# A change to a kernel

A Trainium2 kernel in Tile for eight cores. Each change is traced through the code before it is run; then its result is given, and at the end why.

## The inputs

From the reference program:

~~~python
kernel_name = 'mk_adaln_d1_jaxref_r8_443441'
~~~

The reference program's inputs, by name, type and shape, before any split over the cores:

~~~text
L0_attn_hidden_states: bfloat16 [8, 512, 128]
L0_attn_Wq: bfloat16 [128, 1024]
L0_attn_Wk: bfloat16 [128, 1024]
L0_attn_Wv: bfloat16 [128, 1024]
L0_attn_Wo: bfloat16 [1024, 128]
L0_attn_rel_bias: bfloat16 [32, 16]
L0_ffn_Wg: bfloat16 [8, 128]
L0_ffn_W1: bfloat16 [8, 352, 128]
L0_ffn_W2: bfloat16 [8, 352, 128]
L0_ffn_W3: bfloat16 [8, 128, 352]
L0_c: bfloat16 [8, 128]
L0_wmod: bfloat16 [128, 768]
~~~

## The kernel

This version passes the check below. Lines that stand in the diff are not repeated here, as marked.

~~~python
import numpy as np
from concourse import mybir
import concourse.bass as bass
F = mybir.dt.float32
FR = mybir.dt.float32r
BF = mybir.dt.bfloat16
U32 = mybir.dt.uint32
A = mybir.AluOpType
AF = mybir.ActivationFunctionType
AX = mybir.AxisListType
S, D, H, DK, E, HID = 512, 128, 16, 64, 8, 352
NB, MAXD = 32, 128
SHIFT = 20.0
NEARW = 308
GL = 435
def input_shard_spec():
    ax = ("core_a", "core_b", "hbm")
    return {"L0_attn_hidden_states": (ax, None, None), "L0_c": (ax, None)}
def _bucket(rp):
    rp = np.asarray(rp)
    nb = NB // 2
    ret = (rp > 0).astype(np.int32) * nb
    a = np.abs(rp)
    me = nb // 2
    f = np.maximum(a, 1).astype(np.float32)
    large = me + (np.log(f / np.float32(me)) / np.float32(np.log(MAXD / me)) * np.float32(nb - me)).astype(np.int32)
    large = np.minimum(large, nb - 1)
    return ret + np.where(a < me, a, large)
def _consts():
    n = np.arange(GL)
    oh = np.zeros((NB, GL), np.float32)
    oh[_bucket(217 - n), n] += 1.0
    oh[15] -= 1.0
    dl = np.zeros((NB, 128), np.float32)
    dl[31] += 1.0
    dl[15] -= 1.0
    rel = np.concatenate([oh, dl], 1)
    sel = np.zeros((E, E, 128), np.float32)
    for e in range(E):
        sel[e, e] = 1.0
    return rel, sel.reshape(E, E * 128), np.eye(128, dtype=np.float32)
def low_cols(j):
    return max(0, 128 * j - 90)
def near_end(j):
    return min(S, 128 * j + 218)
def kernel(tc, ins, outs):
    nc = tc.nc
    rel_np, sel_np, eye_np = _consts()
    rel_d = nc.inline_tensor(rel_np, name="c_rel")
    sel_d = nc.inline_tensor(sel_np, name="c_sel")
    eye_d = nc.inline_tensor(eye_np, name="c_eye")
    gscr = nc.dram_tensor("g_scratch", [H, GL], F)
    x_in, c_in = ins["L0_attn_hidden_states"], ins["L0_c"]
    PE, ACT, DVE, POOL = (
        mybir.EngineType.PE,
        mybir.EngineType.Activation,
        mybir.EngineType.DVE,
        mybir.EngineType.Pool,
# ... lines 59 to 70 stand in the diff
        nc.sync.dma_start(eye[:], eye_d[:, :])
        wmod_b = sb.tile([128, 768], BF, name="wmod_b")
        nc.scalar.dma_start(wmod_b[:], ins["L0_wmod"][:, :])
        wq = sb.tile([128, 1024], BF, name="wq")
        nc.sync.dma_start(wq[:], ins["L0_attn_Wq"][:, :])
        wkk = sb.tile([128, 1024], BF, name="wkk")
        nc.sync.dma_start(wkk[:], ins["L0_attn_Wk"][:, :])
        wv = sb.tile([128, 1024], BF, name="wv")
        nc.sync.dma_start(wv[:], ins["L0_attn_Wv"][:, :])
        relc = sb.tile([NB, GL + 128], F, name="relc")
        nc.gpsimd.dma_start(relc[:], rel_d[:, :])
        rb_b = sb.tile([NB, H], BF, name="rb_b")
        nc.gpsimd.dma_start(rb_b[:], ins["L0_attn_rel_bias"][:, :])
        shiftc = sb.tile([128, 1], F, name="shiftc")
# ... lines 85 to 94 stand in the diff
        ot = sb.tile([128, 8, S], FR, name="ot")
        x2 = sb.tile([128, 4, 128], F, name="x2")
        def layernorm(src, tag):
            st = wk.tile([128, 4, 6], F, name="st")
            mv = wk.tile([128, 4, 2], F, name="mv")
            for c in range(4):
                nc.vector.bn_stats(st[:, c, :], src[:, c, :])
                nc.vector.bn_aggr(mv[:, c, :], st[:, c, :])
            rs = wk.tile([128, 4], F, name="rs")
            nc.scalar.activation(rs[:], mv[:, :, 1], AF.Ln, bias=epsc[:, 0:1])
            rstd = wk.tile([128, 4], F, name="rstd")
            nc.scalar.activation(rstd[:], rs[:], AF.Exp, scale=-0.5)
            xh = wk.tile([128, 4, 128], F, name="xh")
            for c in range(4):
                nc.vector.tensor_scalar(xh[:, c, :], src[:, c, :], mv[:, c, 0:1], rstd[:, c : c + 1], op0=A.subtract, op1=A.mult)
            return xh
        xh = layernorm(x_b, "1")
        cf = wk.tile([128, 1], F, name="cf")
        nc.vector.tensor_copy(cf[:], c_b[:])
        e1 = wk.tile([128, 1], F, name="e1")
        ab = wk.tile([128, 1], F, name="ab")
        nc.vector.scalar_tensor_tensor(ab[:], cf[:], -1.0, cf[:], op0=A.mult, op1=A.max)
        nc.scalar.activation(e1[:], ab[:], AF.Exp, scale=-1.0)
        num = wk.tile([128, 1], F, name="num")
        ge = wk.tile([128, 1], F, name="ge")
        nc.vector.tensor_scalar(ge[:], cf[:], 0.0, None, op0=A.is_ge)
        om = wk.tile([128, 1], F, name="om")
        nc.vector.tensor_scalar(om[:], e1[:], -1.0, 1.0, op0=A.mult, op1=A.add)
        nc.vector.scalar_tensor_tensor(num[:], om[:], ge[:, 0:1], e1[:], op0=A.mult, op1=A.add)
        den = wk.tile([128, 1], F, name="den")
        nc.vector.tensor_scalar(den[:], e1[:], 1.0, None, op0=A.add)
        rden = wk.tile([128, 1], F, name="rden")
        nc.vector.reciprocal(rden[:], den[:])
        sc_ = wk.tile([128, 1], F, name="sc_")
# ... lines 129 to 150 stand in the diff
        )
        hh = sb.tile([128, S], BF, name="hh")
        hl = sb.tile([128, S], BF, name="hl")
        hhr = sb.tile([128, S], BF, name="hhr")
        hlr = sb.tile([128, S], BF, name="hlr")
# ... lines 156 to 165 stand in the diff
        nc.sync.dma_start(gscr[:, :], gsb[:])
# ... lines 167 to 174 stand in the diff
        gn_ = wk.tile([128, 2, 128], F, name="gn_")
        nc.vector.tensor_scalar(gn_[:], gpv, -1.0, 0.25, op0=A.mult, op1=A.max)
        ga_ = wk.tile([128, 2, 128], F, name="ga_")
        nc.vector.tensor_tensor(ga_[:], gn_[:], gpv, op=A.max)
        nc.vector.scalar_tensor_tensor(gB[:], sg2[:], -1.0, ga_[:], op0=A.add, op1=A.mult)
        def load_eb(i):
            t = ebp.tile([128, 2, NEARW], F, name="eb")
# ... lines 182 to 443 stand in the diff
~~~

## The check

Each version is built for the chip and then run in the instruction-level simulator with its race detector on. The run must end, and the outputs must be finite and agree with the reference within bounds. A version can fail by a data race, a semaphore race, a deadlock, NaN or inf, wrong values, a read of memory that it has not written, or a refusal by the build. The simulator fills memory that was never written with NaN and refuses most reads of bytes that still belong to an earlier tile. Tile gives a tile its slot at its first write; tiles of one tag take their slots in the order in which the code first writes them, while other ready work may be reordered; a deadlock over slots is found when the kernel is built. The race detector takes semaphore waits and drains, with what follows from them, as order. Queue order serves between TensorE's matmuls and transposes, except in the row-tile case below; on another engine it does not order a compute instruction's write after an earlier compute instruction's read, whatever the distance. It also counts as data races, when nothing orders them, two engines on one PSUM bank and 32-partition quadrant, reads included; two matmuls from different row tiles of one tiling mode into one bank and quadrant; and two Pool instructions in which different Q7 cores both read or both write the same 16 partitions, the cores being counted from each operand's start partition. A wait on an engine's compute instruction covers its earlier compute instructions. Most reads of SBUF or PSUM bytes last written under another tensor's name are refused, padding included.

## Change 1, to the kernel above

~~~diff
--- before.py
+++ after.py
@@ -59,12 +59,12 @@
     )
     with tc.sbuf_pool(name="sb", bufs=1) as sb, tc.sbuf_pool(name="wk", bufs=1) as wk, tc.sbuf_pool(
         name="nz", bufs=2
-    ) as nz, tc.sbuf_pool(name="fw", bufs=3) as fw, tc.psum_pool(
+    ) as nz, tc.sbuf_pool(name="fw", bufs=5) as fw, tc.psum_pool(
         name="ps", bufs=1
-    ) as ps, tc.sbuf_pool(name="ebp", bufs=3) as ebp, tc.sbuf_pool(name="pp", bufs=6) as pp:
+    ) as ps, tc.sbuf_pool(name="ebp", bufs=4) as ebp, tc.sbuf_pool(name="pp", bufs=5) as pp:
         nc.scalar.preload_act_table_set("natural_log_exp_and_others")
         x_b = sb.tile([128, 4, 128], BF, name="x_b")
-        nc.sync.dma_start(x_b[:], x_in[0].rearrange("(p c) d -> p c d", c=4))
+        nc.sync.dma_start(x_b[:].rearrange("p (h c) d -> p h c d", h=2), x_in[0].rearrange("(h p c) d -> p h c d", h=2, c=2))
         c_b = sb.tile([128, 1], BF, name="c_b")
         nc.scalar.dma_start(c_b[:], c_in[0:1, :].rearrange("o d -> d o"))
         eye = sb.tile([128, 128], F, name="eye")
@@ -85,10 +85,12 @@
         nc.vector.memset(shiftc[:], -SHIFT)
         epsc = sb.tile([128, 1], F, name="epsc")
         nc.vector.memset(epsc[:], 1e-5)
+        nhalf = sb.tile([128, 2], F, name="nhalf")
+        nc.vector.memset(nhalf[:], -0.5)
         vt = sb.tile([128, 4, 8, 3, 64], FR, name="vt")
         nc.gpsimd.memset(vt[:, :, :, 1, :].bitcast(F), 1.0)
-        iot = sb.tile([128, 4, E], F, name="iot")
-        nc.gpsimd.iota(iot[:], pattern=[[0, 4], [1, E]], base=0, channel_multiplier=0, allow_small_or_imprecise_dtypes=True)
+        iot = sb.tile([128, 2, E], F, name="iot")
+        nc.gpsimd.iota(iot[:], pattern=[[0, 2], [1, E]], base=0, channel_multiplier=0, allow_small_or_imprecise_dtypes=True)
         modv = sb.tile([128, 4], F, name="modv")
         gB = sb.tile([128, 2, 128], F, name="gB")
         clow = sb.tile([128, H], F, name="clow")
@@ -129,22 +131,29 @@
         nc.vector.tensor_mul(sc_[:], num[:], rden[:])
         sc = wk.tile([128, 1], F, name="sc")
         nc.vector.tensor_mul(sc[:], sc_[:], cf[:])
-        scB = wk.tile([128, 128], F, name="scB")
-        nc.vector.tensor_copy(scB[:], sc[:, 0:1].to_broadcast([128, 128]))
-        wmod = sb.tile([128, 768], F, name="wmod")
-        nc.gpsimd.tensor_copy(wmod[:], wmod_b[:])
+        scp = wk.tile([128, 3], BF, name="scp")
+        nc.vector.tensor_copy(scp[:, 0:1], sc[:])
+        scr1 = wk.tile([128, 1], F, name="scr1")
+        nc.vector.tensor_tensor(scr1[:], sc[:], scp[:, 0:1], op=A.subtract)
+        nc.vector.tensor_copy(scp[:, 1:2], scr1[:])
+        scr2 = wk.tile([128, 1], F, name="scr2")
+        nc.vector.tensor_tensor(scr2[:], scr1[:], scp[:, 1:2], op=A.subtract)
+        nc.vector.tensor_copy(scp[:, 2:3], scr2[:])
         mp = ps.tile([128, 512], F, name="mp", tag="m")
         for n, i in enumerate((0, 1, 3, 4)):
-            nc.tensor.matmul(mp[:, n : n + 1], wmod[:, i * 128 : (i + 1) * 128], sc[:], start=True, stop=True)
+            for k in range(3):
+                nc.tensor.matmul(
+                    mp[:, n : n + 1], wmod_b[:, i * 128 : (i + 1) * 128], scp[:, k : k + 1], start=(k == 0), stop=(k == 2)
+                )
         nc.vector.tensor_copy(modv[:], mp[:, 0:4])
         nc.vector.tensor_scalar(modv[:, 1:4:2], modv[:, 1:4:2], 1.0, None, op0=A.add)
-        hT = ps.tile([128, S], F, name="hT", tag="ao")
+        hT = ps.tile([128, S], F, name="hT", tag="g", bufs=3)
         for c in range(4):
             nc.tensor.transpose(hT[:, c * 128 : (c + 1) * 128], xh[:, c, :], eye[:])
         h32 = wk.tile([128, S], F, name="h32")
         nc.scalar.activation(
-            h32[:].rearrange("d (p c) -> d c p", c=4),
-            hT[:].rearrange("d (c p) -> d c p", c=4),
+            h32[:].rearrange("d (h p c) -> d h c p", h=2, c=2),
+            hT[:].rearrange("d (h c p) -> d h c p", h=2, c=2),
             AF.Identity,
             bias=modv[:, 0:1],
             scale=modv[:, 1:2],
@@ -156,10 +165,10 @@
         nc.vector.tensor_copy(hh[:], h32[:])
         nc.vector.tensor_tensor(hl[:], h32[:], hh[:], op=A.subtract)
         nc.scalar.copy(hhr[:], hh[:, ::-1])
-        nc.gpsimd.tensor_copy(hlr[:], hl[:, ::-1])
+        nc.vector.tensor_copy(hlr[:], hl[:, ::-1])
         rb = wk.tile([NB, H], F, name="rb")
         nc.gpsimd.tensor_copy(rb[:], rb_b[:])
-        gps = ps.tile([H, GL], F, name="gps", tag="ao")
+        gps = ps.tile([H, GL], F, name="gps", tag="g", bufs=3)
         nc.tensor.matmul(gps[:], rb[:], relc[:, 0:GL], start=True, stop=True)
         gsb = wk.tile([H, GL], F, name="gsb")
         nc.scalar.activation(gsb[:], gps[:], AF.Exp)
@@ -167,8 +176,18 @@
         mp2 = ps.tile([128, 512], F, name="mp2", tag="m")
         nc.tensor.matmul(mp2[:, 256:272], relc[:, GL : GL + 128], rb[:], start=True, stop=True)
         nc.vector.tensor_scalar(clow[:], mp2[:, 256:272], -SHIFT, None, op0=A.add)
+        scB = wk.tile([128, 3, 128], BF, name="scB")
+        for k in range(3):
+            nc.vector.tensor_copy(scB[:, k, :], scp[:, k : k + 1].to_broadcast([128, 128]))
         for n, i in enumerate((2, 5)):
-            nc.tensor.matmul(mp2[:, n * 128 : n * 128 + 128], scB[:], wmod[:, i * 128 : (i + 1) * 128], start=True, stop=True)
+            for k in range(3):
+                nc.tensor.matmul(
+                    mp2[:, n * 128 : n * 128 + 128],
+                    scB[:, k, :],
+                    wmod_b[:, i * 128 : (i + 1) * 128],
+                    start=(k == 0),
+                    stop=(k == 2),
+                )
         gpv = mp2[:, 0:256].rearrange("p (n d) -> p n d", n=2)
         sg2 = wk.tile([128, 2, 128], F, name="sg2")
         nc.vector.tensor_scalar(sg2[:], gpv, 0.0, 2.0, op0=A.is_ge, op1=A.mult)
@@ -182,262 +201,357 @@
             g0 = gscr[2 * i : 2 * i + 2, :]
             nc.sync.dma_start(t[:], bass.AP(tensor=g0.tensor, offset=g0.offset, ap=[[1, 128], [GL, 2], [1, NEARW]]))
             return t
-        ebs = {0: load_eb(0), 1: load_eb(1)}
+        ebs = {(0, 0): load_eb(0), (0, 1): load_eb(1)}
         wo_b = sb.tile([128, 8, 128], BF, name="wo_b")
         nc.sync.dma_start(wo_b[:], ins["L0_attn_Wo"].rearrange("(c p) d -> p c d", p=128))
         selr_f = sb.tile([E, E, 128], F, name="selr_f")
         nc.sync.dma_start(selr_f[:], sel_d.rearrange("a (b c) -> a b c", b=E))
         wg_b = sb.tile([E, 128], BF, name="wg_b")
         nc.sync.dma_start(wg_b[:], ins["L0_ffn_Wg"][:, :])
-        w3b = sb.tile([128, E, HID], BF, name="w3b")
-        nc.sync.dma_start(w3b[:], ins["L0_ffn_W3"].rearrange("e d h -> d e h"))
+        w3t = sb.tile([128, 3, E, 128], BF, name="w3t")
         w1t = sb.tile([128, E * HID], BF, name="w1t")
         w2t = sb.tile([128, E * HID], BF, name="w2t")
         nc.sync.dma_start_transpose(w1t[:], ins["L0_ffn_W1"].rearrange("e h d -> (e h) d"))
         nc.sync.dma_start_transpose(w2t[:], ins["L0_ffn_W2"].rearrange("e h d -> (e h) d"))
+        for u, h0 in enumerate((0, 128, 256)):
+            hs = min(128, HID - h0)
+            nc.sync.dma_start_transpose(
+                w3t[0:hs, u, :, :].rearrange("h e d -> h (e d)"),
+                ins["L0_ffn_W3"].rearrange("e d h -> (e d) h")[:, h0 : h0 + hs],
+            )
         wo_r = sb.tile([128, 8, 128], FR, name="wo_r")
         nc.gpsimd.tensor_copy(wo_r[:], wo_b[:])
         selr = sb.tile([E, E, 128], BF, name="selr")
-        eyeb = sb.tile([128, 128], BF, name="eyeb")
-        nc.gpsimd.tensor_copy(eyeb[:], eye[:])
+        wgf = wk.tile([E, 128], F, name="wgf")
+        nc.gpsimd.tensor_copy(wgf[:], wg_b[:])
         nc.gpsimd.tensor_copy(selr[:], selr_f[:])
         qk_hi = sb.tile([128, 8, 2, S], BF, name="qk_hi")
         qk_lo = sb.tile([128, 8, 2, S], BF, name="qk_lo")
-        tags = ["sp", "sp", "pv"]
-        nproj = [0]
-        def ptile():
-            t = tags[nproj[0] % 3]
-            nproj[0] += 1
-            return ps.tile([128, 2, S], F, name="prj", tag=t, bufs=2 if t == "sp" else 1)
-        with tc.manual_schedule(engines={PE}):
-            def proj_qk(i):
-                pj = ptile()
-                for m, (w, hs_) in enumerate(((wq, (hh, hl)), (wkk, (hhr, hlr)))):
-                    for n in range(2):
-                        nc.tensor.matmul(pj[:, m, :], w[:, i * 128 : (i + 1) * 128], hs_[n][:], start=(n == 0), stop=(n == 1))
-                nc.scalar.copy(qk_hi[:, i, :, :], pj[:])
-                nc.vector.tensor_tensor(qk_lo[:, i, :, :], pj[:], qk_hi[:, i, :, :], op=A.subtract)
-            def proj_v(j):
-                pj = ptile()
-                rev = slice((3 - j) * 128, (4 - j) * 128)
-                for half in range(2):
-                    for n, src in enumerate((hhr, hlr)):
+        NQ = S // 2
+        def gtile(shape, name, dt=F):
+            return ps.tile(shape, dt, name=name, tag="g", bufs=3)
+        def proj_qk(i):
+            for m, (w, hs_) in enumerate(((wq, (hh, hl)), (wkk, (hhr, hlr)))):
+                pj = gtile([128, S], "prj")
+                for n in range(2):
+                    nc.tensor.matmul(pj[:], w[:, i * 128 : (i + 1) * 128], hs_[n][:], start=(n == 0), stop=(n == 1))
+                nc.scalar.copy(qk_hi[:, i, m, :], pj[:])
+                nc.vector.tensor_tensor(qk_lo[:, i, m, :], pj[:], qk_hi[:, i, m, :], op=A.subtract)
+        def proj_v(j, half):
+            pj = gtile([128, S], "prv")
+            rev = slice((3 - j) * 128, (4 - j) * 128)
+            for n, src in enumerate((hhr, hlr)):
+                nc.tensor.matmul(pj[:], src[:, rev], wv[:, half * 512 : (half + 1) * 512], start=(n == 0), stop=(n == 1))
+            srcv = pj[:].rearrange("p (h u d) -> p h u d", u=2, d=64)
+            dst = vt[:, j, half * 4 : half * 4 + 4, 0:3:2, :]
+            if j % 2:
+                nc.vector.tensor_copy(dst, srcv)
+            else:
+                nc.scalar.copy(dst, srcv)
+        Ps, pvt, ozt = {}, {}, {}
+        JU = {0: ((0, 1), (2, 3)), 1: ((1, 2), (3, 0))}
+        def scores(s, u):
+            h, i = s
+            q0 = h * NQ
+            sp = ps.tile([128, 2, 2, NQ], F, name="sp", tag="sp", bufs=2)
+            P = pp.tile([128, 2, 2, NQ], FR, name="P")
+            for g, j in enumerate(JU[h][u]):
+                for n, (kk, qq) in enumerate(((qk_hi, qk_hi), (qk_lo, qk_hi), (qk_hi, qk_lo))):
+                    for a in range(2):
+                        r = slice(a * 64, a * 64 + 64)
                         nc.tensor.matmul(
-                            pj[:, half, :], src[:, rev], wv[:, half * 512 : (half + 1) * 512], start=(n == 0), stop=(n == 1)
+                            sp[:, a, g, :],
+                            kk[r, i, 1, (3 - j) * 128 : (4 - j) * 128],
+                            qq[r, i, 0, q0 : q0 + NQ],
+                            start=(n == 0 and g == 0),
+                            stop=(n == 2),
+                            skip_group_check=True,
                         )
-                src = pj[:].rearrange("p a (h u d) -> p (a h) u d", u=2, d=64)
-                if j % 2:
-                    nc.vector.tensor_copy(vt[:, j, :, 0:3:2, :], src)
-                else:
-                    nc.scalar.copy(vt[:, j, :, 0:3:2, :], src)
-            proj_qk(0)
-            for j in range(4):
-                proj_v(j)
-            for i in range(1, 8):
-                proj_qk(i)
-        Ps = {}
-        pvt = {}
-        ozt = {}
-        def scores(i, j):
-            sp = ps.tile([128, 2, S], F, name="sp", tag="sp", bufs=2)
-            hi, lo = qk_hi, qk_lo
-            for n, (kk, qq) in enumerate(((hi, hi), (lo, hi), (hi, lo))):
-                for a in range(2):
-                    r = slice(a * 64, a * 64 + 64)
-                    nc.tensor.matmul(
-                        sp[:, a, :],
-                        kk[r, i, 1, (3 - j) * 128 : (4 - j) * 128],
-                        qq[r, i, 0, :],
-                        start=(n == 0),
-                        stop=(n == 2),
+            if (h, u) == (1, 0):
+                nc.scalar.activation(P[:], sp[:], AF.Exp, bias=shiftc[:, 0:1], scale=0.25)
+            for g, j in enumerate(JU[h][u]):
+                lc = min(max(low_cols(j) - q0, 0), NQ)
+                ne = min(max(near_end(j) - q0, 0), NQ)
+                if (h, u) != (1, 0):
+                    for a in range(2):
+                        if lc:
+                            nc.scalar.activation(
+                                P[:, a, g, 0:lc],
+                                sp[:, a, g, 0:lc],
+                                AF.Exp,
+                                bias=clow[:, 2 * i + a : 2 * i + a + 1],
+                                scale=0.25,
+                            )
+                    if lc < NQ:
+                        nc.scalar.activation(
+                            P[:, :, g, lc:NQ], sp[:, :, g, lc:NQ], AF.Exp, bias=shiftc[:, 0:1], scale=0.25
+                        )
+                if ne > lc:
+                    m0 = q0 + lc - 128 * j + 90
+                    eng = nc.vector if (h, j) in ((0, 1), (1, 3)) else nc.gpsimd
+                    eng.tensor_tensor(
+                        P[:, :, g, lc:ne], P[:, :, g, lc:ne].bitcast(F), ebs[s][:, :, m0 : m0 + ne - lc], op=A.mult
                     )
-            P = pp.tile([128, 2, S], FR, name="P")
-            lc, ne = low_cols(j), near_end(j)
-            if lc:
-                for a in range(2):
-                    nc.scalar.activation(
-                        P[:, a, 0:lc], sp[:, a, 0:lc], AF.Exp, bias=clow[:, 2 * i + a : 2 * i + a + 1], scale=0.25
-                    )
-            nc.scalar.activation(P[:, :, lc:S], sp[:, :, lc:S], AF.Exp, bias=shiftc[:, 0:1], scale=0.25)
-            m0 = lc - 128 * j + 90
-            eng = nc.vector if j in (0, 3) else nc.gpsimd
-            eng.tensor_tensor(
-                P[:, :, lc:ne], P[:, :, lc:ne].bitcast(F), ebs[i][:, :, m0 : m0 + ne - lc], op=A.mult
-            )
-            Ps[i, j] = P
-        def pv(i, j):
-            if j == 0:
-                pvt[i] = ps.tile([128, 2, S], F, name="pv", tag="pv", bufs=1)
-            P = Ps.pop((i, j))
+            Ps[s, u] = P
+        def pv(s):
+            h, i = s
+            t = ps.tile([128, 2, NQ], F, name="pv", tag="m")
+            for u in range(2):
+                P = Ps.pop((s, u))
+                for g, j in enumerate(JU[h][u]):
+                    for a in range(2):
+                        nc.tensor.matmul(
+                            t[:, a, :],
+                            vt[:, j, i, a : a + 2, :].rearrange("p u d -> p (u d)"),
+                            P[:, a, g, :],
+                            start=(u == 0 and g == 0 and a == 0),
+                            stop=(u == 1 and g == 1),
+                            skip_group_check=True,
+                        )
+            pvt[s] = t
+        def evac(s):
+            t = pvt.pop(s)
+            oz = nz.tile([128, NQ], F, name="oz")
+            lnz = nz.tile([128, NQ], F, name="lnz")
             for a in range(2):
-                nc.tensor.matmul(pvt[i][:, a, :], vt[:, j, i, a : a + 2, :].rearrange("p u d -> p (u d)"), P[:, a, :], start=(j == 0), stop=(j == 3))
-            if j == 3:
-                oz = nz.tile([128, S], F, name="oz")
-                lnz = nz.tile([128, S], F, name="lnz")
-                for a in range(2):
-                    o, z = a * 64, 64 - a * 64
-                    nc.scalar.activation(lnz[o : o + 64, :], pvt[i][z : z + 64, a, :], AF.Ln)
-                    nc.vector.tensor_copy(oz[o : o + 64, :], pvt[i][o : o + 64, a, :])
-                ozt[i] = (oz, lnz)
-        def norm(i):
-            oz, rz = ozt.pop(i)
+                o, z = a * 64, 64 - a * 64
+                nc.scalar.activation(lnz[o : o + 64, :], t[z : z + 64, a, :], AF.Ln)
+                nc.vector.tensor_copy(oz[o : o + 64, :], t[o : o + 64, a, :])
+            ozt[s] = (oz, lnz)
+        def norm(s):
+            h, i = s
+            oz, rz = ozt.pop(s)
             nc.scalar.activation(rz[:], rz[:], AF.Exp, scale=-1.0)
             nc.vector.tensor_tensor(
-                ot[:, i, :].rearrange("k (c p) -> k p c", c=4),
-                oz[:].rearrange("k (p c) -> k p c", c=4),
-                rz[:].rearrange("k (p c) -> k p c", c=4),
+                ot[:, i, h * NQ : (h + 1) * NQ].rearrange("k (c p) -> k p c", c=2),
+                oz[:].rearrange("k (p c) -> k p c", c=2),
+                rz[:].rearrange("k (p c) -> k p c", c=2),
                 op=A.mult,
             )
-        ao = ps.tile([128, 4, 128], F, name="ao", tag="ao")
-        def wo_mm(i):
-            for c in range(4):
+        aos = {}
+        def wo_mm(h):
+            ao = gtile([128, 2, 128], "ao")
+            for i in range(8):
+                for c in range(2):
+                    nc.tensor.matmul(
+                        ao[:, c, :],
+                        ot[:, i, h * NQ + c * 128 : h * NQ + (c + 1) * 128],
+                        wo_r[:, i, :],
+                        start=(i == 0 and c == 0),
+                        stop=(i == 7),
+                        skip_group_check=True,
+                    )
+            aos[h] = ao
+        h2f = sb.tile([128, S], F, name="h2f")
+        h2b = sb.tile([128, S], BF, name="h2b")
+        wT = sb.tile([E, S], BF, name="wT")
+        wgT = wk.tile([128, E], F, name="wgT")
+        def wg_prep():
+            t = gtile([128, E], "wgp")
+            nc.tensor.transpose(t[:], wgf[:], eye[0:E, 0:E])
+            nc.vector.tensor_copy(wgT[:], t[:])
+        xh2s, h2ps, scss, wts = {}, {}, {}, {}
+        def ln2_a(h):
+            ao = aos.pop(h)
+            cs = slice(2 * h, 2 * h + 2)
+            tmp = nz.tile([128, 2, 128], F, name="tmp")
+            nc.vector.tensor_tensor(tmp[:], ao[:], gB[:, 0:1, :].to_broadcast([128, 2, 128]), op=A.mult)
+            nc.vector.tensor_tensor(x2[:, cs, :], tmp[:], x_b[:, cs, :], op=A.add)
+            st = nz.tile([128, 2, 6], F, name="st2")
+            mv = nz.tile([128, 2, 2], F, name="mv2")
+            for c in range(2):
+                nc.vector.bn_stats(st[:, c, :], x2[:, 2 * h + c, :])
+                nc.vector.bn_aggr(mv[:, c, :], st[:, c, :])
+            rs = nz.tile([128, 2], F, name="rs2")
+            nc.vector.tensor_scalar(rs[:], mv[:, :, 1], 1e-5, None, op0=A.add)
+            rstd = nz.tile([128, 2], F, name="rstd2")
+            nc.gpsimd.tensor_tensor(rstd[:], rs[:], nhalf[:], op=A.pow)
+            xh2 = nz.tile([128, 2, 128], F, name="xh2")
+            for c in range(2):
+                nc.vector.tensor_scalar(
+                    xh2[:, c, :], x2[:, 2 * h + c, :], mv[:, c, 0:1], rstd[:, c : c + 1], op0=A.subtract, op1=A.mult
+                )
+            xh2s[h] = xh2
+        def ln2_b(h):
+            xh2 = xh2s.pop(h)
+            t = gtile([128, NQ], "hT2")
+            for c in range(2):
+                nc.tensor.transpose(t[:, c * 128 : (c + 1) * 128], xh2[:, c, :], eye[:])
+            hs_ = slice(h * NQ, (h + 1) * NQ)
+            nc.vector.tensor_scalar(h2f[:, hs_], t[:], modv[:, 3:4], modv[:, 2:3], op0=A.mult, op1=A.add)
+            nc.vector.tensor_copy(h2b[:, hs_], h2f[:, hs_])
+        def router_a(h):
+            t = gtile([128, 2, E], "scp2")
+            for c in range(2):
                 nc.tensor.matmul(
-                    ao[:, c, :],
-                    ot[:, i, c * 128 : (c + 1) * 128],
-                    wo_r[:, i, :],
-                    start=(i == 0 and c == 0),
-                    stop=(i == 7),
-                    skip_group_check=True,
+                    t[:, c, :], h2f[:, h * NQ + c * 128 : h * NQ + (c + 1) * 128], wgT[:], start=True, stop=True
                 )
-        w3t = sb.tile([128, 24, 128], BF, name="w3t")
-        chunks = [(e, h0, min(128, HID - h0)) for e in range(E) for h0 in (0, 128, 256)]
-        def w3_group(g):
-            tp = ps.tile([128, 8, 128], BF, name="tp", tag="m")
-            for u in range(8):
-                e, h0, hs = chunks[g * 8 + u]
-                nc.tensor.transpose(tp[0:hs, u, :], w3b[:, e, h0 : h0 + hs], eyeb[:])
-            for u in range(8):
-                e, h0, hs = chunks[g * 8 + u]
-                nc.vector.tensor_copy(w3t[0:hs, g * 8 + u, :], tp[0:hs, u, :])
-        LAG = 2
-        with tc.manual_schedule(engines={PE, ACT, DVE}):
-            batches = [(i, h) for i in range(8) for h in range(2)]
-            for b in range(16 + LAG):
-                if b < 16:
-                    i, h = batches[b]
-                    if h == 0 and i + 2 < 8:
-                        ebs[i + 2] = load_eb(i + 2)
-                    scores(i, 2 * h)
-                    scores(i, 2 * h + 1)
-                if b >= LAG:
-                    i, h = batches[b - LAG]
-                    pv(i, 2 * h)
-                    pv(i, 2 * h + 1)
-                    if h == 0 and i >= 1:
-                        norm(i - 1)
-                    if h == 1 and i >= 1:
-                        wo_mm(i - 1)
-                    if h == 1 and i in (3, 4, 5):
-                        w3_group(i - 3)
-            norm(7)
-            wo_mm(7)
-        dums = wk.tile([128, 1], F, name="dums")
-        nc.scalar.activation(dums[:], epsc[:], AF.Silu)
-        tmp = wk.tile([128, 4, 128], F, name="tmp", tag="tt")
-        nc.vector.tensor_tensor(tmp[:], ao[:], gB[:, 0:1, :].to_broadcast([128, 4, 128]), op=A.mult)
-        nc.vector.tensor_tensor(x2[:], tmp[:], x_b[:], op=A.add)
-        xh2 = layernorm(x2, "2")
-        hT2 = ps.tile([128, S], F, name="hT2", tag="m")
-        for c in range(4):
-            nc.tensor.transpose(hT2[:, c * 128 : (c + 1) * 128], xh2[:, c, :], eye[:])
-        h2f = sb.tile([128, S], F, name="h2f")
-        nc.scalar.activation(h2f[:], hT2[:], AF.Identity, bias=modv[:, 2:3], scale=modv[:, 3:4])
-        h2b = sb.tile([128, S], BF, name="h2b")
-        nc.vector.tensor_copy(h2b[:], h2f[:])
-        rt = ps.tile([128, 512], F, name="rt", tag="ao")
-        wgf = wk.tile([E, 128], F, name="wgf")
-        nc.gpsimd.tensor_copy(wgf[:], wg_b[:])
-        nc.tensor.transpose(rt[:, 64 : 64 + E], wgf[:], eye[0:E, 0:E])
-        wgT = wk.tile([128, E], F, name="wgT")
-        nc.vector.tensor_copy(wgT[:], rt[:, 64 : 64 + E])
-        scp = rt[:, 0:32].rearrange("p (c e) -> p c e", c=4)
-        for c in range(4):
-            nc.tensor.matmul(scp[:, c, :], h2f[:, c * 128 : (c + 1) * 128], wgT[:], start=True, stop=True)
-        scs = wk.tile([128, 4, E], F, name="scs")
-        nc.vector.tensor_copy(scs[:], scp)
-        m8 = wk.tile([128, 4, 8], F, name="m8")
-        i8 = wk.tile([128, 4, 8], U32, name="i8")
-        for c in range(4):
-            nc.vector.max(m8[:, c, :], scs[:, c, :])
-            nc.vector.max_index(i8[:, c, :], m8[:, c, :], scs[:, c, :])
-        idf = wk.tile([128, 4, 2], F, name="idf")
-        nc.vector.tensor_copy(idf[:], i8[:, :, 0:2])
-        mk0 = wk.tile([128, 4, E], F, name="mk0")
-        mk1 = wk.tile([128, 4, E], F, name="mk1")
-        nc.vector.tensor_tensor(mk0[:], iot[:], idf[:, :, 0:1].to_broadcast([128, 4, E]), op=A.is_equal)
-        nc.vector.tensor_tensor(mk1[:], iot[:], idf[:, :, 1:2].to_broadcast([128, 4, E]), op=A.is_equal)
-        mk = wk.tile([128, 4, E], F, name="mk")
-        nc.vector.tensor_tensor(mk[:], mk0[:], mk1[:], op=A.add)
-        wt = wk.tile([128, 4, E], F, name="wt")
-        nc.vector.tensor_tensor(wt[:], mk[:], scs[:], op=A.mult)
-        wtp = ps.tile([E, S], F, name="wtp", tag="m")
-        for c in range(4):
-            nc.tensor.transpose(wtp[:, c * 128 : (c + 1) * 128], wt[:, c, :], eye[:])
-        wT = sb.tile([E, S], BF, name="wT")
-        nc.vector.tensor_copy(wT[:], wtp[:])
-        y = ps.tile([128, 4, 128], F, name="y", tag="ao")
-        gus, xws, acts = {}, {}, {}
-        def gate(ci):
-            e, h0, hs = chunks[ci]
+            scs = nz.tile([128, 2, E], F, name="scs")
+            nc.vector.tensor_copy(scs[:], t[:])
+            m8 = nz.tile([128, 2, 8], F, name="m8")
+            i8 = nz.tile([128, 2, 8], U32, name="i8")
+            for c in range(2):
+                nc.vector.max(m8[:, c, :], scs[:, c, :])
+                nc.vector.max_index(i8[:, c, :], m8[:, c, :], scs[:, c, :])
+            idf = nz.tile([128, 2, 2], F, name="idf")
+            nc.vector.tensor_copy(idf[:], i8[:, :, 0:2])
+            mk0 = nz.tile([128, 2, E], F, name="mk0")
+            mk1 = nz.tile([128, 2, E], F, name="mk1")
+            nc.vector.tensor_tensor(mk0[:], iot[:], idf[:, :, 0:1].to_broadcast([128, 2, E]), op=A.is_equal)
+            nc.vector.tensor_tensor(mk1[:], iot[:], idf[:, :, 1:2].to_broadcast([128, 2, E]), op=A.is_equal)
+            mk = nz.tile([128, 2, E], F, name="mk")
+            nc.vector.tensor_tensor(mk[:], mk0[:], mk1[:], op=A.add)
+            wt = nz.tile([128, 2, E], F, name="wt")
+            nc.vector.tensor_tensor(wt[:], mk[:], scs[:], op=A.mult)
+            wts[h] = wt
+        def router_b(h):
+            wt = wts.pop(h)
+            t = gtile([E, NQ], "wtp")
+            for c in range(2):
+                nc.tensor.transpose(t[:, c * 128 : (c + 1) * 128], wt[:, c, :], eye[:])
+            nc.vector.tensor_copy(wT[:, h * NQ : (h + 1) * NQ], t[:])
+        chunks = [(e, u, h0, min(128, HID - h0)) for e in range(E) for u, h0 in enumerate((0, 128, 256))]
+        gus, sgs, xws, acts, ys = {}, {}, {}, {}, {}
+        def gate(h, ci):
+            e, u, h0, hs = chunks[ci]
             col = e * HID + h0
-            t = tags[ci % 3]
-            gu = ps.tile([128, 2, S], F, name="gu", tag=t, bufs=2 if t == "sp" else 1)
-            nc.tensor.matmul(gu[0:hs, 0, :], w1t[:, col : col + hs], h2b[:], start=True, stop=True)
-            sg = fw.tile([128, S], BF, name="sg")
-            nc.scalar.activation(sg[0:hs, :], gu[0:hs, 0, :], AF.Silu)
-            gus[ci] = (gu, sg)
-        def wbx(e):
-            wb = ps.tile([128, S], F, name="wb", tag="m")
-            nc.tensor.matmul(wb[:], selr[:, e, :], wT[:], start=True, stop=True)
-            wbs = fw.tile([128, S], BF, name="wbs")
+            if ci % 2 == 0:
+                gus[h, ci // 2] = ps.tile([128, 2, 2, NQ], F, name="gu", tag="sp", bufs=2)
+            gu = gus[h, ci // 2]
+            nc.tensor.matmul(
+                gu[0:hs, 0, ci % 2, :],
+                w1t[:, col : col + hs],
+                h2b[:, h * NQ : (h + 1) * NQ],
+                start=(ci % 2 == 0),
+                stop=True,
+                skip_group_check=True,
+            )
+            sg = fw.tile([128, NQ], BF, name="sg")
+            nc.scalar.activation(sg[0:hs, :], gu[0:hs, 0, ci % 2, :], AF.Silu)
+            sgs[h, ci] = sg
+        def wbx(h, e):
+            wb = gtile([128, NQ], "wb")
+            nc.tensor.matmul(wb[:], selr[:, e, :], wT[:, h * NQ : (h + 1) * NQ], start=True, stop=True)
+            wbs = fw.tile([128, NQ], BF, name="wbs")
             nc.scalar.copy(wbs[:], wb[:])
-            xw = fw.tile([128, S], BF, name="xw")
-            nc.gpsimd.tensor_tensor(xw[:], wbs[:], h2b[:], op=A.mult)
-            xws[e] = xw
-        def upm(ci):
-            e, h0, hs = chunks[ci]
+            xw = fw.tile([128, NQ], BF, name="xw")
+            nc.gpsimd.tensor_tensor(xw[:], wbs[:], h2b[:, h * NQ : (h + 1) * NQ], op=A.mult)
+            xws[h, e] = xw
+        def upm(h, ci):
+            e, u, h0, hs = chunks[ci]
             col = e * HID + h0
-            gu, sg = gus.pop(ci)
-            nc.tensor.matmul(gu[0:hs, 1, :], w2t[:, col : col + hs], xws[e][:], start=True, stop=True)
-            act = fw.tile([128, S], BF, name="act")
-            nc.vector.tensor_tensor(act[0:hs, :], gu[0:hs, 1, :], sg[0:hs, :], op=A.mult)
-            acts[ci] = act
-        def ymm(ci):
-            e, h0, hs = chunks[ci]
-            act = acts.pop(ci)
-            for c in range(4):
+            gu, sg = gus[h, ci // 2], sgs.pop((h, ci))
+            nc.tensor.matmul(
+                gu[0:hs, 1, ci % 2, :],
+                w2t[:, col : col + hs],
+                xws[h, e][:],
+                start=(ci % 2 == 0),
+                stop=True,
+                skip_group_check=True,
+            )
+            act = fw.tile([128, NQ], BF, name="act")
+            nc.vector.tensor_tensor(act[0:hs, :], gu[0:hs, 1, ci % 2, :], sg[0:hs, :], op=A.mult)
+            acts[h, ci] = act
+        def ymm(h, ci):
+            e, u, h0, hs = chunks[ci]
+            if ci == 0:
+                ys[h] = ps.tile([128, 2, 128], F, name="y", tag="m")
+            act = acts.pop((h, ci))
+            for c in range(2):
                 nc.tensor.matmul(
-                    y[:, c, :],
+                    ys[h][:, c, :],
                     act[0:hs, c * 128 : (c + 1) * 128],
-                    w3t[0:hs, ci, :],
+                    w3t[0:hs, u, e, :],
                     start=(ci == 0 and c == 0),
                     stop=(ci == 23),
                     skip_group_check=True,
                 )
-        with tc.manual_schedule(engines={PE, ACT, DVE, POOL}):
-            gate(0)
-            gate(1)
-            wbx(0)
-            wbx(1)
-            for ci in range(24):
-                if ci % 3 == 0 and ci and ci // 3 + 1 < E:
-                    wbx(ci // 3 + 1)
-                if ci + 2 < 24:
-                    gate(ci + 2)
-                upm(ci)
-                if ci >= 2:
-                    ymm(ci - 2)
-            ymm(22)
-            ymm(23)
-        t2 = wk.tile([128, 4, 128], F, name="t2", tag="tt")
-        nc.vector.tensor_tensor(t2[:], y[:], gB[:, 1:2, :].to_broadcast([128, 4, 128]), op=A.mult)
-        mine = sb.tile([128, 4, 128], BF, name="mine")
-        nc.vector.tensor_tensor(mine[:], t2[:], x2[:], op=A.add)
-        every = sb.tile([128, 8, 512], BF, name="every")
-        with tc.collective(replica_groups=[list(range(8))], shared_outs=[every[:]], sems=1) as cc:
-            (recv,) = cc.sems
-            cc.remote_dma_broadcast_einops(
-                every[:], mine[:].rearrange("p c d -> p (c d)"), remote_sem=recv, repeat="R p f -> S p R f"
+        mine = sb.tile([128, 2, 2, 128], BF, name="mine")
+        def ffn_step(h, k):
+            if k == 0:
+                gate(h, 0)
+                gate(h, 1)
+                wbx(h, 0)
+                wbx(h, 1)
+            if k % 3 == 0 and k and k // 3 + 1 < E:
+                wbx(h, k // 3 + 1)
+            if k + 2 < 24:
+                gate(h, k + 2)
+            if k < 24:
+                upm(h, k)
+            if k >= 2:
+                ymm(h, k - 2)
+        def finish_half(h):
+            y = ys.pop(h)
+            t2 = nz.tile([128, 2, 128], F, name="t2")
+            nc.vector.tensor_tensor(t2[:], y[:], gB[:, 1:2, :].to_broadcast([128, 2, 128]), op=A.mult)
+            nc.vector.tensor_tensor(mine[:, h, :, :], t2[:], x2[:, 2 * h : 2 * h + 2, :], op=A.add)
+        every = [sb.tile([128, 8, 256], BF, name=f"every{h}") for h in range(2)]
+        def exchange(h):
+            with tc.collective(replica_groups=[list(range(8))], shared_outs=[every[h][:]], sems=1) as cc:
+                (recv,) = cc.sems
+                cc.remote_dma_broadcast_einops(
+                    every[h][:],
+                    mine[:, h, :, :].rearrange("p c d -> p (c d)"),
+                    remote_sem=recv,
+                    repeat="R p f -> S p R f",
+                )
+                cc.wait_inc(recv, 16, acquire=[every[h][:]])
+            nc.sync.dma_start(
+                outs[0][:, h * NQ : (h + 1) * NQ, :].rearrange("r (p c) d -> p r (c d)", c=2), every[h][:]
             )
-            cc.wait_inc(recv, 16, acquire=[every[:]])
-        nc.sync.dma_start(outs[0].rearrange("r (p c) d -> p r (c d)", c=4), every[:])
+        SL = [(h, i) for h in range(2) for i in range(8)]
+        with tc.manual_schedule(engines={PE, ACT}):
+            proj_qk(0)
+            proj_qk(1)
+            for j in range(4):
+                proj_v(j, 0)
+            for n in range(17):
+                s = SL[n] if n < 16 else None
+                ps_ = SL[n - 1] if n >= 1 else None
+                if s and n + 2 < 16:
+                    ebs[SL[n + 2]] = load_eb(SL[n + 2][1])
+                if s:
+                    scores(s, 0)
+                    scores(s, 1)
+                if n < 6:
+                    proj_qk(n + 2)
+                if n in (1, 2):
+                    proj_v(2 * n - 2, 1)
+                    proj_v(2 * n - 1, 1)
+                if ps_:
+                    pv(ps_)
+                    evac(ps_)
+                    norm(ps_)
+                if n == 5:
+                    wg_prep()
+                if n == 9:
+                    wo_mm(0)
+                    ln2_a(0)
+                if n == 10:
+                    ln2_b(0)
+                if n == 11:
+                    router_a(0)
+                if n == 12:
+                    router_b(0)
+        dums = wk.tile([128, 1], F, name="dums")
+        with tc.manual_schedule(engines={PE, ACT}):
+            nc.scalar.activation(dums[:], ot[:, 7, NQ : NQ + 1].bitcast(F), AF.Silu)
+            for k in range(26):
+                ffn_step(0, k)
+                if k == 2:
+                    wo_mm(1)
+                    ln2_a(1)
+                if k == 8:
+                    ln2_b(1)
+                if k == 12:
+                    router_a(1)
+                if k == 17:
+                    router_b(1)
+            finish_half(0)
+        exchange(0)
+        with tc.manual_schedule(engines={PE, ACT}):
+            for k in range(26):
+                ffn_step(1, k)
+            finish_half(1)
+        exchange(1)
~~~

### Trace

1. Hunks in order.
 - Pools: `fw` 3→5, `ebp` 3→4, `pp` 6→5. The load of `x_b` becomes (h p c).
 - Constants: `nhalf` is added, and `iot` shrinks to two chunks.
 - Modulation: three bf16 pieces `scp` against `wmod_b` replace `wmod` in `mp` and `mp2`. `hT` and `gps` move to tag "g", bufs 3.
 - `hlr` moves from Pool to DVE.
 - `w3t` is loaded by three DMA transposes.
 - Attention: half-query steps `s=(h,i)`. `sp` becomes [128,2,2,256], and `pv` becomes one bank under tag "m".
 - LN2 and router run per half, with `pow` on Pool.
 - FFN: `gu` [128,2,2,256] holds two chunks, with `start=(ci % 2 == 0)`.
 - Two collectives, `every0` and `every1`.

2. Does PSUM fit? "m" is one bank. "g" has three buffers of at most 2 KiB, so three banks. "sp" and `gu` are 2·2·256·4 = 4 KiB, two banks, times two buffers, so four. The sum is 8 of 8 banks, and no other tag is left. In SBUF, `pp` is 5·4 KiB and `ebp` 4·2464 bytes. `wmod`, `w3b` and the full-width FFN buffers go away. The total cannot be formed from the printed lines alone, and the net growth is small.

3. Token mapping. Row = 256h + 2p + c. `h32[:].rearrange("d (h p c) -> d h c p", h=2, c=2)` puts transposed block 2h+c at that index. `norm` writes `ot` as (c p) inside each half, and `wo_mm` reads `h * NQ + c * 128`. The store uses "r (p c) d" on the same half. These agree.

4. Modulation pieces. `scp[:, 0:1]`, `1:2` and `2:3` are each written before the matmuls. Each group of three in `mp` opens with `start=(k == 0)` and closes before the next one opens, so a later bit clear harms no open sum. `mp2` works the same way, and its columns 256:272 are already complete.

5. Score groups. Matmuls with `r` at 0 and at 64 are different row tiles. Do they meet in one bank? `sp[:, a, g, :]` has 2·256·4 = 2 KiB per a, so a picks the bank. They do not meet. For g=0, n=0 the start clears all 128 partitions of the bank. At g=1, n=0 there is no start and the bits are clear, so it overwrites; n=1 and 2 add. The output has M=128 in every case, so no quadrant is missed.

6. Near and far columns.
 - h=0, j=1: lc=38, ne=256, m0=128·0+38−128+90=0, width 218.
 - h=0, j=0: m0=90, width 218, end 308 = NEARW.
 - h=0, j=3: lc=256, ne=256, so no multiply and the full width uses `clow`.
 - h=1, j=1: lc=0, ne=90, m0=218, end 308.
 - h=1, j=3: lc=38, m0=0.
 - h=1, j=0: ne=0, so no multiply.

 Every column of P is written before `pv` reads it.

7. `pv` and `evac`. Both a now share one bank. The first matmul clears 128 partitions, and a=1 overwrites. In `evac`, ACT with a=1 reads partitions 0-63 while DVE with a=0 also reads 0-63 of that bank. That would be a collision if unordered, but Tile serializes two engines on one bank within a tensor. It closes.

8. Slots. At step n, two P of n and two of n−1 are live, 4 of 5. Tag "m" follows `pv` 0..15, `y` of half 0, `y` of half 1. The second `y` is first written at k=2 of half 1, after `finish_half(0)` has been issued, so its reader exists. For `gu`, at even k `gate(k+2)` opens pair k/2+1. Pair k/2 is live, and pair k/2−1 ended with `upm(k-1)`, so two buffers are enough. `xw`, `sg` and `act` stay within 5. The "g" tiles each have a reader that needs no later "g" tile. No cycle is seen.

9. New operands. Pool `pow` uses SBUF tiles `rs` and `nhalf`, so there is no PSUM operand. `w3t` transposes write 128 or 96 partitions, both multiples of 16, of bf16; the 96-wide source may take the slower path. They stay on the sync queue. Later reads `w3t[0:hs, u, e, :]` stay within the written rows.

10. FFN start flags. `chunks` has hs = 128, 128, 96 repeating. The pairs are:
 - (0,1): 128 and 128.
 - (2,3): 96 and 128.
 - (4,5): 128 and 96.
 - (8,9): 96 and 128 again.

 Does the single start cover the second chunk? For ci=2, `gu[0:96, 0, 0, :]` is written with start true. The Trainium skill's PSUM page says the clear takes the whole 2 KiB bank over only the quadrants that the matmul writes, so partitions 0-95. ci=3 then writes `gu[0:128, 0, 1, :]` with `start=(ci % 2 == 0)` false. On partitions 96-127, columns 256-511, nothing in this tile cleared the bits.

11. What do those bits and bytes hold? The tile takes an "sp" slot whose last tenant was a score tile of step (1,7). That tile wrote all 128 partitions and both g halves with matmuls, so the bits are set and the bytes are old scores. ci=3 therefore adds onto bytes last written under `sp`. No memset or start comes between: `gate` has only this one matmul per chunk. `upm` repeats the fault in bank 1: ci=2 clears 96 partitions, and ci=3 covers 128. `skip_group_check=True` removes the group check. The pair (0,1) before it is sound.

12. How does it show? An accumulating matmul reads its destination. The check refuses a read of bytes last written under another tensor's name, and quadrant 3 still belongs to the score tile. If that check does not look at accumulation reads, Silu and `act` for rows 96-127 of expert 1's first chunk carry score values, and `y` is wrong.

13. Remaining places. `ymm` opens with ci=0, c=0 at 128 output partitions (M is the token count), so its bank clears fully; hs is only the contraction there. `wo_mm` does likewise. The exchange of half 0 reads `mine[:, 0]` while half 1 writes `mine[:, 1]`, which are disjoint bytes.

14. Weighing. The one fault found is certain on every schedule: `gate(0, 3)` accumulates onto 32 partitions that the 96-row start did not clear. The forecast is a refusal for stale bytes of the earlier score tile at that matmul, with wrong values as the nearest alternative.

Verdict before the run: it reads memory that it has not written, or goes out of bounds (chance of passing: 27 in 100).

### Result

The version read memory that it had not written, or went out of bounds.

~~~text
concourse.bass_interp.WorkerFailure: Worker process crashed during simulation: 1 (exit code 1), 2 (exit code 1), 3 (exit code 1), 4 (exit code 1), 5 (exit code 1), 6 (exit code 1), 7 (exit code 1), 8 (exit code 1)
Worker 1 raised RuntimeError: Attempt to read data for psum tensor gu_1398 (id: 85) accessed memory that's potentially conflicting with
- sp_1321 (line 256, id: 79)
(The other workers' errors are in this exception's `raised`, and on stderr.)
~~~

## Trying a fix

Steps 10 to 12 found it. `gu_1398` is likely the tile of pair (2,3), whose 128-row second chunk adds onto partitions 96-127, uncleared by the 96-row start; `sp_1321` is the score tile formerly there. Each chunk needs its own start, in `gate` and `upm` alike.

~~~diff
--- before.py
+++ after.py
@@ -423,5 +423,5 @@
                 w1t[:, col : col + hs],
                 h2b[:, h * NQ : (h + 1) * NQ],
-                start=(ci % 2 == 0),
+                start=True,
                 stop=True,
                 skip_group_check=True,
@@ -446,5 +446,5 @@
                 w2t[:, col : col + hs],
                 xws[h, e][:],
-                start=(ci % 2 == 0),
+                start=True,
                 stop=True,
                 skip_group_check=True,
~~~

Each chunk is one complete matmul, so its own start makes it overwrite all of its rows. The clear touches bits, not the finished neighbour's data, as with the columns of `mp`. Slots, waits and the 8 banks stay the same. The remaining risk is a later fault that the crash hid, in the second half of the FFN or in the two exchanges, which is moderate. Chance of passing: 80 in 100.

The patched version passed the check.

The run confirms that with both start flags changed the program completes and its values hold; the patched version was not run on a chip. The patch cures the fault and adds no wait; it gives up only the single start per bank, while the packing of two chunks in a tile stays. The try says that each chunk needs its own start, which is more than the fault asks: in a pair whose second chunk is no taller than its first, such as (0,1) or (4,5), the single start covers both. No run tested the `gate` hunk or the `upm` hunk alone. The printed code shows no further place to mend.

## Why change 1 failed

The rule is from the Trainium skill's PSUM page: a starting matmul clears the written-bits of its 2 KiB bank only on the quadrants it writes, and a later matmul without start adds where a bit is still set. By the same page a chip would add the stale scores without an error and give wrong values (not run). The earlier kernel gave each of these matmuls its own bank and `start=True`.

The trace in hindsight. The forecast was right. Steps 10 and 11 decided it. Recounted: with two slots and 32 score tiles, the second `gu` takes the slot of the (1,7), u=1 tile, which fits the step (1,7) that step 11 names. Step 12 left open whether the check sees an accumulation's read of its destination; the message, gone once each matmul has its own start, settles that it does. One side remark was false, and it did not bear on the verdict: the SBUF part of step 2. It said that the total could not be formed and that the net growth was small. Every line it needed stands in the listing or the diff, and by the tile shapes the change frees about 12 KB per partition (`wmod`, `w3b`, `pp` and `fw` shrink or go by more than `ebp` and `nz` grow). The build went through, which settles that space sufficed. The patched version, which changes only the two start flags, bears out for the check the closings on slots, `evac` and the score groups.

To carry over. When several matmuls of differing output heights are packed into one PSUM bank with a single start, compare the quadrants that the starting matmul writes with those of each later one. If a later one is taller, its extra quadrants add onto the slot's earlier contents wherever their written-bits are still set.
